# A change to a kernel

A Trainium2 kernel in raw Bass. Each change is traced through the code before it is run; then its result is given, and at the end why.

## The inputs

The reference program's inputs, by name, type and shape:

~~~text
x: float32 [128, 64, 128]
adj: int32 [128, 64, 64]
L0_gnn_W: float32 [128, 128]
L0_gnn_a: float32 [256, 1]
L0_ffn_Wg: float32 [8, 128]
L0_ffn_bg: float32 [8]
L0_ffn_W1: float32 [8, 512, 128]
L0_ffn_b1: float32 [8, 512]
L0_ffn_W2: float32 [8, 128, 512]
L0_ffn_b2: float32 [8, 128]
L1_gnn_weight: float32 [3, 128, 128]
L1_gnn_w_ih: float32 [384, 128]
L1_gnn_w_hh: float32 [384, 128]
L1_gnn_b_ih: float32 [384]
L1_gnn_b_hh: float32 [384]
L1_ffn_gate_w: float32 [128, 16]
L1_ffn_gate_b: float32 [16]
L1_ffn_w1: float32 [16, 128, 256]
L1_ffn_w2: float32 [16, 128, 256]
L1_ffn_w3: float32 [16, 256, 128]
~~~

## The kernel

This version passes the check below. Parts that the changes do not touch are left out, as marked.

~~~python
import concourse.bass as bass
from concourse import mybir
from contextlib import ExitStack
F32 = mybir.dt.float32
BF16 = mybir.dt.bfloat16
I32 = mybir.dt.int32
U32 = mybir.dt.uint32
ALU = mybir.AluOpType
ACT = mybir.ActivationFunctionType
AX = mybir.AxisListType
P = 128
GRAPHS, N, D = 128, 64, 128
TOKENS = GRAPHS * N
NT = TOKENS // P
# ... lines 15 to 24 stand in the diff
E1, H1 = 16, 256
TOPK = 2
LAYERS = 3
REGION = TOKENS + P
ROW = D + 1
class Steps:
    def __init__(self, sem, names):
        self.sem, self.names = sem, names.split()
    def upto(self, name, s):
        return s * len(self.names) + (self.names.index(name) + 1)
def wait(eng, steps, name, s):
    if type(s) is int and s < 0:
        return
    eng.wait_ge(steps.sem, steps.upto(name, s))
def alone(eng, c):
    eng.nop(nofuse=True)
def behind(at, n):
    return type(at.s) is not int or at.s >= n
class At:
    def __init__(self, i, j):
        self.i, self.j = i, j
        self.s = 2 * i + j if type(i) is int else (i * 2 + j if j >= 0 else i * 2 - (-j))
        self.b = j % 2
        k = j // 2
        self.half = i + k if type(i) is int or k >= 0 else i - (-k)
    def back(self, n):
        return self.s - n
def prev(at):
# ... lines 53 to 59 stand in the diff
        def sb(name, shape, dt=F32):
            return ctx.enter_context(nc.sbuf_tensor(name, shape, dt))
        c = Shared()
        c.queue0 = nc.dram_tensor("queue0", (E0 * (REGION + P), ROW), F32, kind="Internal").ap()
        c.queue1 = nc.dram_tensor("queue1", (E1 * (REGION + P), ROW), F32, kind="Internal").ap()
        c.result0 = nc.dram_tensor("result0", (TOPK * TOKENS + 2 * E0 * P, D), F32, kind="Internal").ap()
        c.result1 = nc.dram_tensor("result1", (TOPK * TOKENS + 2 * E1 * P, D), F32, kind="Internal").ap()
        c.x = sb("x_res", [P, NT, D])
        c.ident = sb("ident", [P, P])
        c.before = sb("before", [P, P], BF16)
        c.ones = sb("ones", [P, P], BF16)
        c.iota_e = sb("iota_e", [P, E1 + 1])
        c.region = sb("region", [P, E1 + 1])
        c.carry = sb("carry", [P, E1])
        c.ids = sb("ids", [P, TOPK, NT], I32)
# ... lines 75 to 84 stand in the diff
        c.w_hh = sb("w_hh_sb", [D, 3 * D])
        c.w_agg = sb("w_agg", [D, LAYERS, 3 * D])
        c.b_ih = sb("b_ih_sb", [D, 3])
        c.b_hh = sb("b_hh_sb", [D, 3])
        c.gate1_w = sb("gate1_w_sb", [D, E1])
        c.gate1_b = sb("gate1_b_sb", [P, E1])
        c.filled = ctx.enter_context(nc.semaphore("filled"))
        c.half_made = ctx.enter_context(nc.semaphore("half_made"))
        c.constants_made = ctx.enter_context(nc.semaphore("constants_made"))
        with ExitStack() as stage:
            up = stage.enter_context(nc.sbuf_tensor("w1_sb", [D, E0 * H0], F32))
            down = stage.enter_context(nc.sbuf_tensor("w2_sb", [P, E0 * H0], F32))
            up_b = stage.enter_context(nc.sbuf_tensor("b1_sb", [P, E0 * H0 // P], F32))
            down_b = stage.enter_context(nc.sbuf_tensor("b2_sb", [P, E0 * D], F32))
# ... lines 99 to 104 left out
        with ExitStack() as stage:
            up = stage.enter_context(nc.sbuf_tensor("w12_sb", [D, E1 * 2 * H1], F32))
            down = stage.enter_context(nc.sbuf_tensor("w3_sb", [P, E1 * H1], F32))
            gru_and_routing(nc, c, adj, ((up, w12), (down, w3)))
            experts(nc, c, 1, c.queue1, c.result1, E1, H1 // P, up, down, None, None)
        combine_out(nc, c, out)
class Shared:
    pass
def make_constants(pool, c):
    pool.memset(c.half_neg[:], -0.5).then_inc(c.half_made, 1)
# ... lines 115 to 127 stand in the diff
    pool.wait_ge(c.filled, 2)
    pool.affine_select(out=c.ident[:], in_=c.ident[:], compare_op=ALU.not_equal, fill=1.0,
                       base=0, pattern=[[-1, P]], channel_multiplier=1)
    pool.affine_select(out=c.before[:], in_=c.before[:], compare_op=ALU.is_gt, fill=0.0,
                       base=0, pattern=[[1, P]], channel_multiplier=-1).then_inc(c.constants_made, 1)
    pool.memset(c.pad[:, :, 0:D], 0.0)
    pool.iota(c.pad[:, :, D:ROW].bitcast(I32), pattern=[[P, 2 * E1], [1, 1]],
              base=TOPK * TOKENS, channel_multiplier=1)
# ... lines 136 to 153 left out
        last = v.bn_stats(m.stats[:, t, :], c.x[:, at.s * G + t, :])
# ... lines 155 to 159 left out
        last = v.bn_aggr(m.mv[:, t, :], m.stats[:, t, :])
    last.then_inc(V.sem, 1)
def statistics_3(v, c, m, V, Gs, at):
    wait(v, V, "agg", at.s)
    wait(v, Gs, "shift", at.back(1))
    v.tensor_scalar(m.minus_mean[:], m.mv[:, :, 0], -1.0, None, ALU.mult)
    v.tensor_scalar(m.vare[:], m.mv[:, :, 1], EPS, None, ALU.add).then_inc(V.sem, 1)
def rstd_and_shift(pool, c, m, V, Gs, A, at):
    wait(pool, V, "vare", at.s)
    wait(pool, A, "normed", at.back(1))
    pool.tensor_tensor(m.rstd[:], m.vare[:], c.half_neg[:], ALU.pow).then_inc(Gs.sem, 1)
    wait(pool, Gs, "rstd", at.s)
    pool.tensor_tensor(m.shift[:], m.minus_mean[:], m.rstd[:], ALU.mult).then_inc(Gs.sem, 1)
def normalise(act, c, m, Gs, A, dst, at):
    wait(act, Gs, "shift", at.s)
    for t in range(G):
        last = act.activation(dst[:, t, 0:D], c.x[:, at.s * G + t, :], ACT.Identity,
                              bias=m.shift[:, t:t + 1], scale=m.rstd[:, t:t + 1])
# ... lines 178 to 182 left out
def route_scores(v, r, V, Q, at, experts_n, gate_b):
    s = at.s
    wait(v, Q, "scored", s)
    v.tensor_tensor(r.score[:, :, 0:experts_n], r.ps_score[:, 0:G * experts_n].rearrange("p (t e) -> p t e", t=G),
                    gate_b[:, None, :].to_broadcast([P, G, experts_n]), ALU.add).then_inc(V.sem, 1)
# ... lines 188 to 192 left out
        last = v.max(r.top[b][:, t, :], r.score[:, t, 0:experts_n])
# ... lines 194 to 197 left out
        last = v.max_index(r.where[:, t, :], r.top[b][:, t, :], r.score[:, t, 0:experts_n])
    last.then_inc(V.sem, 1)
def route_hot(v, c, r, V, QR, at, experts_n):
# ... lines 201 to 204 left out
    iota = c.iota_e[:, None, 0:experts_n].to_broadcast([P, G, experts_n])
    for k in range(TOPK):
        v.tensor_tensor(r.hot[k][b][:], iota, bc(r.wheref[:, :, k], experts_n), ALU.is_equal).then_inc(V.sem, 1)
    wait(v, V, "hot1", s)
    wait(v, QR, "ranked", at.back(2))
# ... lines 210 to 213 left out
def route_ranks(v, c, r, V, Q, at, experts_n):
# ... lines 215 to 217 left out
    wait(v, V, "carried", at.back(1))
    v.tensor_tensor(r.rank[:], r.ps_rank[:, 0:G * experts_n].rearrange("p (t e) -> p t e", t=G),
                    carry[:, None, :].to_broadcast([P, G, experts_n]), ALU.add).then_inc(V.sem, 1)
    wait(v, V, "ranked", s)
    v.tensor_tensor(carry, r.ps_rank[:, G * experts_n:(G + 1) * experts_n], carry, ALU.add).then_inc(V.sem, 1)
    for k in range(TOPK):
        v.tensor_tensor(r.pick[k][:], r.hot[k][b][:], r.rank[:], ALU.mult).then_inc(r.picked, 1)
def route_slots(v, r, V, A, at):
    s, b = at.s, at.b
    for k in range(TOPK):
        v.wait_ge(r.picked, s * TOPK + (k + 1))
        v.tensor_reduce(r.slotf[:, k, :], r.pick[k][:], AX.X, ALU.add).then_inc(V.sem, 1)
    wait(v, V, "slot1", s)
    v.tensor_copy(r.slots[b][:], r.slotf[:]).then_inc(V.sem, 1)
    if A:
        wait(v, A, "p1", at.back(1))
    v.tensor_tensor(r.gap[:], r.top[b][:, :, 1], r.top[b][:, :, 0], ALU.subtract).then_inc(V.sem, 1)
def route_vector_3(v, c, r, V, A, at):
    s = at.s
    wait(v, A, "gap_exp", s)
    v.tensor_scalar(r.den[:], r.egap[:], 1.0, None, ALU.add).then_inc(V.sem, 1)
    wait(v, V, "den", s)
    v.reciprocal(c.prob[:, 0, bass.ds(s * G, G)], r.den[:]).then_inc(V.sem, 1)
    wait(v, V, "p0", s)
    v.tensor_tensor(c.prob[:, 1, bass.ds(s * G, G)], r.egap[:], c.prob[:, 0, bass.ds(s * G, G)],
                    ALU.mult).then_inc(V.sem, 1)
def route_tensor(pe, c, r, V, VR, Q, at, experts_n):
    wait(pe, V, "both", at.s)
    wait(pe, VR, "carried", at.back(1))
    for t in range(G + 1):
        cols = r.ps_rank[:, t * experts_n:(t + 1) * experts_n]
# ... lines 249 to 252 left out
def route_buffers(sb, pb, sem, prefix, experts_n):
# ... lines 254 to 259 left out
    r.both = [sb(prefix + f"both{b}", [P, G, experts_n], BF16) for b in range(2)]
# ... lines 261 to 267 left out
    r.rows = [[sb(prefix + f"rows{k}_{b}", [P, G, ROW]) for b in range(2)] for k in range(TOPK)]
# ... lines 269 to 271 left out
def queue_rows(pool, c, r, V, A, queue, at, first=0, last=TOPK * G):
# ... lines 273 to 275 left out
    for k, t in [divmod(m, G) for m in range(first, last)]:
        pool.indirect_dma_start(
            out=queue, out_offset=bass.IndirectOffsetOnAxis(ap=r.slots[at.b][:, k, t:t + 1], axis=0),
            in_=r.rows[k][at.b][:, t, :], in_offset=None).then_inc(r.queued[at.b], 16)
def five_deep(eng, body):
    def step(i, j):
        groups = [At(i, j - lag) for lag in range(5)]
        if type(i) is int:
            groups = [g if 0 <= g.s < NG else None for g in groups]
        body(*groups)
# ... lines 286 to 290 left out
    for n in range(4):
        step(NG // 2, n)
def table_buffers(sb, sem, experts_n):
    b = Shared()
    b.held = sb("t_held", [P, experts_n])
    b.held_i = sb("t_held_i", [P, experts_n], I32)
    b.count_i = sb("t_count_i", [P, experts_n], I32)
    b.count = sb("t_count", [P, experts_n])
# ... lines 299 to 311 stand in the diff
    b.written = sem("t_written")
    b.padded = [sem(f"t_padded{k}") for k in range(2)]
    return b
def tile_table(v, c, b, experts_n):
    count_of = [0]
    def link(instruction):
        count_of[0] += 1
# ... lines 319 to 328 stand in the diff
    link(v.tensor_copy(b.held_i[:], b.held[:]))
    link(v.tensor_scalar(b.count_i[:], b.held_i[:], P.bit_length() - 1, None, ALU.arith_shift_right))
    link(v.tensor_copy(b.count[:], b.count_i[:]))
    link(v.tensor_tensor_scan(b.upto[:, 1:experts_n + 1], b.unit[:], b.count[:], 0.0, ALU.mult, ALU.add))
    link(v.scalar_tensor_tensor(out=b.base[:], in0=b.upto[:], scalar=-float(P),
                                in1=c.region[:, 0:experts_n + 1], op0=ALU.mult, op1=ALU.add))
    link(v.tensor_tensor(b.passed[:], each(b.upto[:, 1:experts_n + 1], experts_n), bc(c.iota_j[:], experts_n),
                         ALU.is_le))
    link(v.tensor_reduce(b.expert[:], b.passed[:], AX.X, ALU.add))
    link(v.tensor_tensor(b.is_it[:], each(c.iota_e[:, 0:experts_n + 1], experts_n + 1),
                         bc(b.expert[:], experts_n + 1), ALU.is_equal))
    link(v.tensor_tensor(b.is_it[:], b.is_it[:], each(b.base[:], experts_n + 1), ALU.mult))
    link(v.tensor_reduce(b.row[:], b.is_it[:], AX.X, ALU.add))
    link(v.scalar_tensor_tensor(out=b.row_i[:], in0=c.iota_j[:], scalar=float(P), in1=b.row[:],
# ... lines 343 to 356 stand in the diff
    eng.dma_start(queue[first:first + per * P, :].rearrange("(u p) r -> p u r", p=P),
                  c.pad[:, experts_n + half * per:experts_n + (half + 1) * per, :]).then_inc(b.padded[half], 16)
    eng.wait_ge(b.carry_made, 1)
    for e in range(half, experts_n, 2):
        at = eng.value_load(c.carry_i[0:1, e:e + 1], min_val=e * REGION, max_val=e * REGION + TOKENS)
        eng.dma_start(queue[bass.ds(at, P), :], c.pad[:, e, :]).then_inc(b.padded[half], 16)
def wait_table(sp, b, experts_n):
    for half in range(2):
        sp.wait_ge(b.padded[half], 16 * (experts_n // 2 + 1))
    sp.wait_ge(b.written, 16 * 2)
def load_share(sp, weights, s, loaded):
    for dst, src in weights:
        share = dst.shape[1] // NG
        sp.dma_start(dst[:, bass.ds(s * share, share)], src[:, bass.ds(s * share, share)]).then_inc(loaded, 16)
def gat_and_routing(nc, c, x, adj, gat_w, gat_wT, gat_a2, gate_w, gate_b, weights, small_weights):
    with ExitStack() as ctx:
        def sb(name, shape, dt=F32):
            return ctx.enter_context(nc.sbuf_tensor("a_" + name, shape, dt))
        def pb(name, shape, dt=F32):
            return ctx.enter_context(nc.psum_tensor("a_" + name, shape, dt))
        def sem(name):
            return ctx.enter_context(nc.semaphore("a_" + name))
# ... lines 379 to 402 left out
        r = route_buffers(sb, pb, sem, "r_", E0)
        table = table_buffers(sb, sem, E0)
        ps_t = pb("ps_t", [P, GN])
        ps_h = pb("ps_h", [P, 2, GN])
# ... lines 407 to 415 left out
        arrived = [sem(f"arrived{b}") for b in range(2)]
# ... lines 417 to 423 left out
        VS = Steps(sem("v_scores"), "ids scores top where wheref hot0 hot1 both")
# ... lines 425 to 433 left out
        def _(sp):
            def load(at, first):
                if not first:
                    sp.wait_ge(arrived[at.b], 32 * at.half)
                    alone(sp, c)
                    wait(sp, VM, "neg", at.back(2))
                    alone(sp, c)
                rows = x[bass.ds(at.s * GN, GN), :]
                sp.dma_start(c.x[:, bass.ds(at.s * G, G), :],
                             rows.rearrange("(t p) d -> p t d", p=P)).then_inc(arrived[at.b], 16)
                sp.dma_start(adj_sb[at.b][:], adj[bass.ds(at.s * GN, GN), :]
                             .rearrange("(t p) d -> p t d", p=P)).then_inc(arrived[at.b], 16)
                if behind(at, 2):
                    load_share(sp, weights, at.back(2), next_loaded)
# ... lines 448 to 466 left out
        def _(pool):
            make_constants(pool, c)
            def body(g0, g1, g2, g3, g4):
                if g4:
                    queue_rows(pool, c, r, VK, AR1, c.queue0, g4, 0, 3)
                if g0:
                    rstd_and_shift(pool, c, norm1, VN1, GN1, AN1, g0)
                if g4:
                    queue_rows(pool, c, r, VK, AR1, c.queue0, g4, 3, 5)
                if g2:
                    rstd_and_shift(pool, c, norm2, VN2, GN2, AN2, g2)
                if g4:
                    queue_rows(pool, c, r, VK, AR1, c.queue0, g4, 5, 8)
            five_deep(pool, body)
        @block.vector
        def _(v):
# ... lines 483 to 489 left out
            def body(g0, g1, g2, g3, g4):
# ... lines 491 to 568 left out
        def _(act):
# ... lines 570 to 572 left out
            def body(g0, g1, g2, g3, g4):
# ... lines 574 to 585 left out
                if g1:
                    wait(act, VA, "centred", g1.s)
                    for q in range(2):
                        rows = slice(q * N, (q + 1) * N)
# ... lines 590 to 617 left out
        def _(pe):
# ... lines 619 to 622 left out
            def body(g0, g1, g2, g3, g4):
# ... lines 624 to 679 left out
def gru_and_routing(nc, c, adj, weights):
    pairs, layers = NG // 2, LAYERS
    with ExitStack() as ctx:
        def sb(name, shape, dt=F32):
            return ctx.enter_context(nc.sbuf_tensor("g_" + name, shape, dt))
        def pb(name, shape, dt=F32):
            return ctx.enter_context(nc.psum_tensor("g_" + name, shape, dt))
        def sem(name):
            return ctx.enter_context(nc.semaphore("g_" + name))
# ... lines 689 to 704 left out
        table = table_buffers(sb, sem, E1)
# ... lines 706 to 715 left out
        arrived = [sem(f"arrived{b}") for b in two]
# ... lines 717 to 727 left out
        QT1, QT2, QT3, QT4 = (Steps(sem(f"q_tail{k}"), n) for k, n in enumerate(("back", "turned", "scored", "ranked")))
# ... lines 729 to 742 left out
        def after(eng, s, u, back=0):
# ... lines 744 to 746 left out
        def after_step(eng, steps, name, u, back=0):
# ... lines 748 to 753 left out
        def _(sp):
            def load(at):
                if type(at.s) is not int or at.s >= 2:
                    sp.wait_ge(arrived[at.b], 32 * at.half)
                    alone(sp, c)
                    wait(sp, VH, "x2", at.back(2))
                    alone(sp, c)
                    wait(sp, VE, "edges", at.back(2))
                    alone(sp, c)
                sp.dma_start(y[at.b][:], results_of(c.result0, at.s)).then_inc(arrived[at.b], 16)
                sp.dma_start(adj_sb[at.b][:], adj[bass.ds(at.s * GN, GN), :]
                             .rearrange("(t p) d -> p t d", p=P)).then_inc(arrived[at.b], 16)
                if behind(at, 2):
                    load_share(sp, weights, at.back(2), next_loaded)
# ... lines 768 to 780 left out
        def _(pool):
            def body(n, has_head, has_run, has_tail):
                late = group(n - 2, 1) if has_tail and (type(n) is not int or n >= 2) else None
                if late:
                    queue_rows(pool, c, r, VK, AT1, c.queue1, late, 0, 4)
                if has_tail:
                    rstd_and_shift(pool, c, tail_norm, VT, GT, AT0, group(n - 1, 0))
                if late:
                    queue_rows(pool, c, r, VK, AT1, c.queue1, late, 4)
                if has_tail:
                    rstd_and_shift(pool, c, tail_norm, VT, GT, AT0, group(n - 1, 1))
                if has_head:
                    rstd_and_shift(pool, c, head_norm, VN, GH, AN, group(n + 1, 0))
                if has_head:
                    rstd_and_shift(pool, c, head_norm, VN, GH, AN, group(n + 1, 1))
                if has_tail:
                    queue_rows(pool, c, r, VK, AT1, c.queue1, group(n - 1, 0))
                if has_tail and not has_run:
                    queue_rows(pool, c, r, VK, AT1, c.queue1, group(n - 1, 1))
            run_steps(pool, body)
        @block.tensor
        def _(pe):
# ... lines 803 to 855 left out
            def body(n, has_head, has_run, has_tail):
# ... lines 857 to 904 left out
        def _(act):
# ... lines 906 to 944 left out
            def body(n, has_head, has_run, has_tail):
                pa = [group(n - 1, b) for b in two] if has_tail else None
                nx = [group(n + 1, b) for b in two] if has_head else None
                order = [(l, b) for l in range(layers) for b in two]
                for k, (l, b) in enumerate(order):
                    if has_run:
                        tok_out(n, l, b)
                    before = (n, *order[k - 1]) if k else (n - 1, *order[-1])
                    if has_run if k else has_tail:
                        gate_z(*before)
                    if k == 5 and has_head and has_run:
                        head(nx[0])
                    if has_run:
                        agg_out(n, l, b)
                    if k == 0 and has_run:
                        head(group(n, 1))
                    if has_run if k else has_tail:
                        new_out(*before)
                    if k == 1 and has_tail and (type(n) is not int or n >= 2):
                        tail_probs(group(n - 2, 1))
                    if k in (2, 3) and has_tail:
                        tail_rows(pa[k - 2])
                    if k in (1, 2) and has_tail:
                        norm_tail(pa[k - 1])
                    if k in (4, 5) and has_head:
                        norm_head(nx[k - 4])
                    if k == 5 and has_tail and not has_head:
                        tail_probs(pa[0])
                    if has_run:
                        gate_r(n, l, b)
                    if k == 5 and has_tail and has_head:
                        tail_probs(pa[0])
                if not has_run and not has_head:
                    tail_probs(pa[1])
                if not has_run and has_head:
                    head(nx[0])
# ... lines 981 to 984 left out
        def _(v):
# ... lines 986 to 989 left out
            def gates_1(n, l, b):
                u = u_of(n, l, b)
                after(v, s_r, u)
                v.scalar_tensor_tensor(out=cand[b][:], in0=ps_hn[b][:], scalar=c.b_hh[:, 2:3], in1=rg[b][:],
                                       op0=ALU.add, op1=ALU.mult).then_inc(VR.sem, 1)
                after_step(v, VR, "reset", u)
                v.tensor_tensor(cand[b][:], ps_n[b][:], cand[b][:], ALU.add).then_inc(VR.sem, 1)
            def gates_2(n, l, b):
# ... lines 998 to 1001 left out
                v.tensor_tensor(rg[b][:], rg[b][:], zg[b][:], ALU.mult).then_inc(VR.sem, 1)
                after_step(v, VR, "scaled", u)
                if l == layers - 1:
                    if type(n) is not int or n >= 1:
                        wait(v, QT1, "back", group(n - 1, b).s)
                v.tensor_tensor(state[l + 1][b][:], rg[b][:], new[b][:], ALU.add).then_inc(VR.sem, 1)
            def add_result(at, k):
                v.wait_ge(arrived[at.b], 32 * at.half + 32)
# ... lines 1010 to 1017 left out
            def make_edges(at):
                v.wait_ge(arrived[at.b], 32 * at.half + 32)
                for q in two:
                    rows = slice(q * N, (q + 1) * N)
# ... lines 1022 to 1024 left out
            def tail_1(at):
                wait(v, QT1, "back", at.s)
                xs = c.x[:, bass.ds(at.s * G, G), :]
                v.tensor_tensor(xs, ps_m[:].rearrange("p (t d) -> p t d", t=G), xs, ALU.add).then_inc(VT.sem, 1)
# ... lines 1029 to 1038 left out
            def body(n, has_head, has_run, has_tail):
                pa = [group(n - 1, b) for b in two] if has_tail else None
                nx = [group(n + 1, b) for b in two] if has_head else None
                for k, (l, b) in enumerate([(l, b) for l in range(layers) for b in two]):
                    if k in (0, 1) and has_tail:
                        tail_1(pa[k])
                    if k == 5 and has_tail and not has_head:
                        route_vector_2(v, c, r, VK, AT2, QT4, pa[1], E1)
                    if has_run:
                        gates_1(n, l, b)
                    if k in (0, 1) and has_tail:
                        tail_2(pa[k])
                        tail_ids(pa[k])
                    if k == 3 and has_tail and not has_run:
                        route_vector_2(v, c, r, VK, AT2, QT4, pa[0], E1)
                    if k in (2, 3) and has_tail:
                        route_vector(v, c, r, VS, QT3, pa[k - 2], E1, c.gate1_b[:], QT4)
                    if k == 4 and has_tail and has_run:
                        route_vector_2(v, c, r, VK, AT2, QT4, pa[0], E1)
                    if k in (4, 5) and has_head:
                        make_edges(nx[k - 4])
                    if k == 5 and has_tail and has_head:
                        route_vector_2(v, c, r, VK, AT2, QT4, pa[1], E1)
                    if has_run:
                        gates_2(n, l, b)
                    if k in (0, 1) and has_head:
                        add_result(nx[0], k)
                    if k == 2 and has_head:
                        head_stats(nx[0])
                        add_result(nx[1], 0)
                    if k == 3 and has_head:
                        add_result(nx[1], 1)
# ... lines 1071 to 1087 stand in the diff
        def pb(name, shape, dt=F32):
# ... lines 1089 to 1256 stand in the diff
                                  scalar=c.prob[:, k, bass.ds(tile, 1)], in1=c.x[:, tile, :],
                                  op0=ALU.mult, op1=ALU.add)
def results_of(result, s):
    return result[bass.ds(s * (TOPK * GN), TOPK * GN), :].rearrange("(t p k) d -> p t k d", p=P, k=TOPK)
def combine_out(nc, c, out):
    buffers = 4
    with ExitStack() as ctx:
        def sem(name):
            return ctx.enter_context(nc.semaphore("o_" + name))
        y = [ctx.enter_context(nc.sbuf_tensor(f"o_y{b}", [P, G, TOPK, D], F32)) for b in range(buffers)]
        arrived = [sem(f"arrived{b}") for b in range(buffers)]
# ... lines 1268 to 1270 left out
        def _(sp):
            def load(s, b):
                sp.dma_start(y[b][:], results_of(c.result1, s)).then_inc(arrived[b], 16)
            def store(s):
                sp.wait_ge(added, s + 1)
                alone(sp, c)
                sp.dma_start(out[bass.ds(s * GN, GN), :].rearrange("(t p) d -> p t d", p=P),
                             c.x[:, bass.ds(s * G, G), :]).then_inc(stored, 16)
# ... lines 1279 to 1288 left out
        def _(act):
            with act.Fori(0, NG // buffers) as i:
                for b in range(buffers):
                    act.wait_ge(arrived[b], (i + 1) * 16)
                    for t in range(G):
                        last = act.activation(y[b][:, t, 1, :], y[b][:, t, 1, :], ACT.Copy,
                                              scale=c.prob[:, 1, bass.ds((i * buffers + b) * G + t, 1)])
                    last.then_inc(scaled, 1)
        @block.vector
        def _(v):
            with v.Fori(0, NG // buffers) as i:
                for b in range(buffers):
                    s = i * buffers + b
                    v.wait_ge(arrived[b], (i + 1) * 16)
# ... lines 1303 to 1308 left out
                    v.tensor_tensor(xs, y[b][:, :, 1, :], xs, ALU.add).then_inc(added, 1)
# ... lines 1310 to 1348 left out
~~~

## The check

Each version is built for the chip and then run in the instruction-level simulator with its race detector on. The run must end, and the outputs must be finite and agree with the reference within bounds. A version can fail by a data race, a semaphore race, a deadlock, NaN or inf, wrong values, a read of memory that it has not written, or a refusal by the build. The simulator fills memory that was never written with NaN and refuses most reads of bytes that still belong to an earlier tile.

## Change 1, to the kernel above

~~~diff
--- before.py
+++ after.py
@@ -15,10 +15,10 @@
 G = 4
 NG = NT // G
 GN = G * P
+PAIR = 2
 UNROLL = 8
 PACK, BITS = 4, 4
-SPAN = PACK + UNROLL
-WORDS = 4
+LEAD = 2
 NEG = -9.0e15
 EPS = 1e-5
 E0, H0 = 8, 512
@@ -53,7 +53,9 @@
     return At(at.i, at.j - 1)
 def tiles_of(experts):
     most = (TOKENS * TOPK - experts) // P + experts
-    return -(-most // UNROLL) * UNROLL
+    return -(-most // 8) * 8
+def words_of(experts):
+    return tiles_of(experts) // PACK
 def program(nc, x, adj, gat_w, gat_wT, gat_a2, gate0_w, gate0_b, w1, b1, w2, b2,
             gnn_wT, w_ihT, w_hhT, b_ih, b_hh, gate1_w, gate1_b, w12, w3, out):
     with ExitStack() as ctx:
@@ -75,10 +77,10 @@
         c.prob = sb("prob", [P, TOPK, NT])
         c.half_neg = sb("half_neg", [P, G])
         c.pad = sb("pad", [P, 2 * E1, ROW])
-        c.iota_j = sb("iota_j", [P, SPAN])
-        c.digit = sb("digit", [P, SPAN])
+        c.iota_j = sb("iota_j", [P, PACK])
+        c.digit = sb("digit", [P, PACK])
         c.tile_row = sb("tile_row", [1, tiles_of(E1)], I32)
-        c.tile_experts = sb("tile_experts", [1, tiles_of(E1) // UNROLL + 1, WORDS], I32)
+        c.tile_words = sb("tile_words", [1, LEAD + words_of(E1) + PACK], I32)
         c.carry_i = sb("carry_i", [1, E1], I32)
         c.gnn_w = sb("gnn_w", [D, LAYERS * D])
         c.w_ih = sb("w_ih_sb", [D, 3 * D])
@@ -115,13 +117,14 @@
     pool.memset(c.ident[:], 0.0).then_inc(c.filled, 1)
     pool.memset(c.before[:], 1.0).then_inc(c.filled, 1)
     pool.memset(c.ones[:], 1.0)
-    for q in range(SPAN):
-        pool.memset(c.digit[:, q:q + 1], float(1 << (BITS * (q % PACK))))
+    for q in range(PACK):
+        pool.memset(c.digit[:, q:q + 1], float(1 << (BITS * q)))
+    pool.memset(c.tile_words[:], 0)
     pool.iota(c.iota_e[:], pattern=[[1, E1 + 1]], base=0, channel_multiplier=0,
               allow_small_or_imprecise_dtypes=True)
     pool.iota(c.region[:], pattern=[[REGION, E1 + 1]], base=0, channel_multiplier=0,
               allow_small_or_imprecise_dtypes=True)
-    pool.iota(c.iota_j[:], pattern=[[1, SPAN]], base=-PACK, channel_multiplier=UNROLL,
+    pool.iota(c.iota_j[:], pattern=[[1, PACK]], base=0, channel_multiplier=PACK,
               allow_small_or_imprecise_dtypes=True)
     for k in range(TOPK):
         pool.iota(c.ids[:, k, :], pattern=[[TOPK * P, NT]], base=k, channel_multiplier=TOPK)
@@ -299,13 +302,13 @@
     b.unit = sb("t_unit", [P, experts_n])
     b.upto = sb("t_upto", [P, experts_n + 1])
     b.base = sb("t_base", [P, experts_n + 1])
-    b.passed = sb("t_passed", [P, SPAN, experts_n])
-    b.is_it = sb("t_is_it", [P, SPAN, experts_n + 1])
-    b.expert = sb("t_expert", [P, SPAN])
-    b.row = sb("t_row", [P, SPAN])
-    b.row_i = sb("t_row_i", [P, SPAN], I32)
-    b.word = sb("t_word", [P, SPAN // PACK])
-    b.word_i = sb("t_word_i", [P, WORDS], I32)
+    b.passed = sb("t_passed", [P, PACK, experts_n])
+    b.is_it = sb("t_is_it", [P, PACK, experts_n + 1])
+    b.expert = sb("t_expert", [P, PACK])
+    b.row = sb("t_row", [P, PACK])
+    b.row_i = sb("t_row_i", [P, PACK], I32)
+    b.word = sb("t_word", [P, 1])
+    b.word_i = sb("t_word_i", [P, 1], I32)
     b.carry_made = sem("t_carry_made")
     b.made = sem("t_made")
     b.step = sem("t_step")
@@ -319,10 +322,9 @@
         instruction.then_inc(b.step, 1)
         v.wait_ge(b.step, count_of[0])
     def each(ap, n):
-        return ap[:, None, :].to_broadcast([P, SPAN, n])
+        return ap[:, None, :].to_broadcast([P, PACK, n])
     v.tensor_copy(c.carry_i[0:1, 0:experts_n], c.carry[0:1, 0:experts_n]).then_inc(b.carry_made, 1)
     v.memset(b.unit[:], 1.0)
-    v.memset(b.word_i[:], 0)
     v.memset(b.upto[:, 0:1], 0.0)
     link(v.scalar_tensor_tensor(out=b.held[:], in0=c.carry[:, 0:experts_n], scalar=float(P - 1),
                                 in1=c.region[:, 0:experts_n], op0=ALU.add, op1=ALU.subtract))
@@ -343,14 +345,15 @@
                                 op0=ALU.mult, op1=ALU.add))
     link(v.tensor_scalar(b.expert[:], b.expert[:], float(experts_n - 1), None, ALU.min))
     link(v.tensor_tensor(b.expert[:], b.expert[:], c.digit[:], ALU.mult))
-    link(v.tensor_reduce(b.word[:], b.expert[:].rearrange("p (w q) -> p w q", q=PACK), AX.X, ALU.add))
-    v.tensor_copy(b.word_i[:, 0:SPAN // PACK], b.word[:]).then_inc(b.made, 1)
+    link(v.tensor_reduce(b.word[:], b.expert[:], AX.X, ALU.add))
+    v.tensor_copy(b.word_i[:], b.word[:]).then_inc(b.made, 1)
 def write_table(eng, c, b, experts_n):
-    rounds = tiles_of(experts_n) // UNROLL
+    words = words_of(experts_n)
     eng.wait_ge(b.made, 1)
-    eng.dma_start(c.tile_row[0:1, 0:rounds * UNROLL].rearrange("o (i k) -> o i k", k=UNROLL),
-                  b.row_i[0:rounds, PACK:SPAN]).then_inc(b.written, 16)
-    eng.dma_start(c.tile_experts[0:1, 0:rounds + 1, :], b.word_i[0:rounds + 1, :]).then_inc(b.written, 16)
+    eng.dma_start(c.tile_row[0:1, 0:words * PACK].rearrange("o (w q) -> o w q", q=PACK),
+                  b.row_i[0:words, :]).then_inc(b.written, 16)
+    eng.dma_start(c.tile_words[0:1, LEAD:LEAD + words].rearrange("o (w q) -> o w q", q=1),
+                  b.word_i[0:words, :]).then_inc(b.written, 16)
 def pad_queues(eng, c, b, queue, experts_n, half):
     per = experts_n // 2
     first = experts_n * REGION + half * per * P
@@ -1071,17 +1074,19 @@
                         head_stats(nx[1])
             run_steps(v, body)
             tile_table(v, c, table, E1)
-class Tile:
+class Pair:
     def __init__(self, i, k):
         self.i, self.k = i + k // UNROLL if k >= 0 or type(i) is int else i - (-(k // UNROLL)), k % UNROLL
-        self.j = self.i * UNROLL + self.k
+        self.s = self.i * UNROLL + self.k
     def done(self, back=0):
-        return self.j + (1 - back) if back <= 1 else self.j - (back - 1)
+        return self.s + (1 - back) if back <= 1 else self.s - (back - 1)
     def first(self, n):
-        return type(self.i) is int and self.j < n
+        return type(self.i) is int and self.s < n
 def experts(nc, c, layer, queue, result, experts_n, chunks, up, down, up_b, down_b):
-    tiles = tiles_of(experts_n)
-    wide = 512
+    pairs = tiles_of(experts_n) // PAIR
+    wide, held_pairs = 512, 4
+    up_lag, down_lag = 2, 4
+    on_act = chunks - 1
     with ExitStack() as ctx:
         def sb(name, shape, dt=F32):
             return ctx.enter_context(nc.sbuf_tensor(f"e{layer}_" + name, shape, dt))
@@ -1089,168 +1094,195 @@
             return ctx.enter_context(nc.psum_tensor(f"e{layer}_" + name, shape, dt))
         def sem(name):
             return ctx.enter_context(nc.semaphore(f"e{layer}_" + name))
-        xq = [sb(f"xq{k}", [P, ROW]) for k in range(UNROLL)]
-        xT = [sb(f"xT{b}", [P, P]) for b in range(2)]
-        up_of = [sb(f"up_of{b}", [P, wide]) for b in range(2)]
-        th = sb("th", [P, H1])
-        gated = [sb(f"gated{b}", [P, H1]) for b in range(2)]
-        hT = [sb(f"hT{b}", [P, chunks * P]) for b in range(4)]
-        ids = [sb(f"ids{k}", [P, 1]) for k in range(UNROLL)]
-        y = [sb(f"y{k}", [P, D]) for k in range(UNROLL)]
+        xq = [sb(f"xq{k}", [P, PAIR, ROW]) for k in range(held_pairs)]
+        xT = [sb(f"xT{b}", [P, PAIR, P]) for b in range(4)]
+        up_of = [sb(f"up_of{b}", [P, PAIR, wide]) for b in range(4)]
+        gate = [sb(f"gate{b}", [P, PAIR, H1]) for b in range(4)] if layer else None
+        hT = [sb(f"hT{b}", [P, PAIR, chunks * P]) for b in range(4)]
+        ids = [sb(f"ids{k}", [P, PAIR, 1]) for k in range(UNROLL)]
+        y = [sb(f"y{k}", [P, PAIR, D]) for k in range(UNROLL)]
         ps_x = [pb(f"ps_x{b}", [P, 512]) for b in range(2)]
-        ps_h = [pb(f"ps_h{b}", [P, wide]) for b in range(2)]
+        ps_h = [pb(f"ps_h{b}", [P, PAIR, wide]) for b in range(2)]
         ps_y = [pb(f"ps_y{b}", [P, 512]) for b in range(2)]
-        arrived = [sem(f"arrived{k}") for k in range(UNROLL)]
-        x_turned, xT_copied, h_made, hT_ready = sem("x_turned"), sem("xT_copied"), sem("h_made"), sem("hT_ready")
-        up_copied, ids_copied = sem("up_copied"), sem("ids_copied")
-        h_tanh, h_gated, y_made, y_copied = sem("h_tanh"), sem("h_gated"), sem("y_made"), sem("y_copied")
+        arrived = [sem(f"arrived{k}") for k in range(held_pairs)]
+        x_turned, xT_copied, ids_copied, up_copied = sem("x_turned"), sem("xT_copied"), sem("ids_copied"), sem("up_copied")
+        h_made, gate_made, hT_act, hT_vec = sem("h_made"), sem("gate_made"), sem("hT_act"), sem("hT_vec")
+        y_made, y_copied = sem("y_made"), sem("y_copied")
         sent = [sem(f"sent{k}") for k in range(UNROLL)]
-        def steps(eng, body, weights_used=False):
+        def steps(eng, body, first_word=0, words=0):
             held = []
             def step(i, k):
-                lagged = [Tile(i, k - lag) for lag in (0, 1, 3)]
-                if weights_used:
-                    for lag, t in zip((0, 1, 3), lagged):
-                        t.held, t.word = held, (k - lag) // PACK + 1
+                now, at_up, at_down = (Pair(i, k - lag) for lag in (0, up_lag, down_lag))
+                if words and k == 0:
+                    at = i * (UNROLL * PAIR // PACK) + first_word
+                    held[:] = nc.values_load_multi_w_load_instructions(
+                        c.tile_words[0:1, bass.ds(at, words)], engines=[eng.engine], min_val=0,
+                        max_val=(1 << (BITS * PACK)) - 1,
+                        skip_runtime_bounds_check_because="expert_of masks what it takes from a word")[1]
+                def expert_of(lag, t):
+                    tile = (k - lag) * PAIR + t
+                    return (held[tile // PACK + LEAD - first_word] >> (BITS * (tile % PACK))) & (experts_n - 1)
                 if type(i) is int:
-                    lagged = [t if 0 <= t.j < tiles else None for t in lagged]
-                body(*lagged, lambda: load_words(i, k))
-            def load_words(i, k):
-                if weights_used and k == 0:
-                    row = c.tile_experts[0:1, bass.ds(i, 1), :].rearrange("p i w -> p (i w)")
-                    held[:] = [nc.values_load_multi_w_load_instructions(
-                        row, engines=[eng.engine], min_val=0, max_val=(1 << (BITS * PACK)) - 1,
-                        skip_runtime_bounds_check_because="expert_of masks what it takes from a word")[1]]
+                    now, at_up, at_down = (p if 0 <= p.s < pairs else None for p in (now, at_up, at_down))
+                body(now, at_up, at_down, expert_of)
             for k in range(UNROLL):
                 step(0, k)
-            with eng.Fori(1, tiles // UNROLL) as i:
+            with eng.Fori(1, pairs // UNROLL) as i:
                 for k in range(UNROLL):
                     step(i, k)
-            for k in range(3):
-                step(tiles // UNROLL, k)
+            for k in range(pairs % UNROLL + down_lag):
+                step(pairs // UNROLL, k)
         block = ctx.enter_context(nc.Block())
         @block.sync
         def _(sp):
-            def load(t):
-                at = sp.value_load(c.tile_row[0:1, bass.ds(t.j, 1)], min_val=0,
-                                   max_val=experts_n * (REGION + P) - P)
-                if not t.first(UNROLL):
-                    sp.wait_ge(ids_copied, t.done(UNROLL))
+            def load(p, rows):
+                if not p.first(held_pairs):
+                    sp.wait_ge(ids_copied, p.done(held_pairs))
                     alone(sp, c)
-                    sp.wait_ge(x_turned, t.done(UNROLL))
-                    alone(sp, c)
-                sp.dma_start(xq[t.k][:], queue[bass.ds(at, P), :]).then_inc(arrived[t.k], 16)
-            for k in range(UNROLL):
-                load(Tile(0, k))
-            with sp.Fori(1, tiles // UNROLL) as i:
-                for k in range(UNROLL):
-                    load(Tile(i, k))
+                for t in range(PAIR):
+                    sp.dma_start(xq[p.k % held_pairs][:, t, :], queue[bass.ds(rows[t], P), :]
+                                 ).then_inc(arrived[p.k % held_pairs], 16)
+            def some(i, first, last):
+                for k in range(first, last, 2):
+                    at = i * (UNROLL * PAIR) + k * PAIR
+                    rows = nc.values_load_multi_w_load_instructions(
+                        c.tile_row[0:1, bass.ds(at, 2 * PAIR)], engines=[sp.engine], min_val=0,
+                        max_val=experts_n * (REGION + P) - P,
+                        skip_runtime_bounds_check_because="the table holds rows of the queue only")[1]
+                    load(Pair(i, k), rows[0:PAIR])
+                    load(Pair(i, k + 1), rows[PAIR:2 * PAIR])
+            some(0, 0, UNROLL)
+            with sp.Fori(1, pairs // UNROLL) as i:
+                some(i, 0, UNROLL)
+            some(pairs // UNROLL, 0, pairs % UNROLL)
         @block.gpsimd
         def _(pool):
-            def send(t0, t1, t3, words):
-                if t3 is None:
-                    return
-                pool.wait_ge(y_copied, t3.done())
-                alone(pool, c)
-                pool.indirect_dma_start(
-                    out=result, out_offset=bass.IndirectOffsetOnAxis(ap=ids[t3.k][:].bitcast(U32), axis=0),
-                    in_=y[t3.k][:], in_offset=None).then_inc(sent[t3.k], 16)
-            steps(pool, send)
+            def body(now, at_up, at_down, expert_of):
+                if at_down:
+                    pool.wait_ge(y_copied, at_down.done())
+                    alone(pool, c)
+                    for t in range(PAIR):
+                        pool.indirect_dma_start(
+                            out=result, out_offset=bass.IndirectOffsetOnAxis(ap=ids[at_down.k][:, t, :].bitcast(U32), axis=0),
+                            in_=y[at_down.k][:, t, :], in_offset=None).then_inc(sent[at_down.k], 16)
+            steps(pool, body)
             for k in range(UNROLL):
-                pool.wait_ge(sent[k], 16 * tiles // UNROLL)
-        def expert_of(t):
-            return (t.held[0][t.word] >> (BITS * (t.k % PACK))) & (experts_n - 1)
+                pool.wait_ge(sent[k], 16 * PAIR * (pairs // UNROLL + (k < pairs % UNROLL)))
         @block.tensor
         def _(pe):
-            def body(t0, t1, t3, words):
-                if t0:
-                    pe.wait_ge(arrived[t0.k], 16 * (t0.i + 1))
-                    if not t0.first(2):
-                        pe.wait_ge(xT_copied, t0.done(2))
-                    pe.transpose(ps_x[t0.k % 2][:, 0:P], xq[t0.k][:, 0:D], c.ident[:]).then_inc(x_turned, 1)
-                if t1:
-                    pe.wait_ge(xT_copied, t1.done())
-                    pe.wait_ge(up_copied, t1.done())
-                    if not t1.first(2):
-                        pe.wait_ge(hT_ready, t1.done(2))
-                    for q in range(wide // P):
-                        last = pe.matmul(ps_h[t1.k % 2][:, q * P:(q + 1) * P],
-                                         up_of[t1.k % 2][:, q * P:(q + 1) * P], xT[t1.k % 2][:],
-                                         start=True, stop=True)
+            def body(now, at_up, at_down, expert_of):
+                if now:
+                    b = now.k % 2
+                    pe.wait_ge(arrived[now.k % held_pairs], now.i * (16 * PAIR * 2) + 16 * PAIR * (now.k // held_pairs + 1))
+                    if not now.first(2):
+                        pe.wait_ge(xT_copied, now.done(2))
+                    for t in range(PAIR):
+                        last = pe.transpose(ps_x[b][:, t * P:(t + 1) * P], xq[now.k % held_pairs][:, t, 0:D], c.ident[:])
+                    last.then_inc(x_turned, 1)
+                if at_up:
+                    b = at_up.k % 2
+                    pe.wait_ge(xT_copied, at_up.done())
+                    pe.wait_ge(up_copied, at_up.done())
+                    if not at_up.first(2):
+                        if layer == 0:
+                            pe.wait_ge(hT_act, at_up.done(2))
+                        pe.wait_ge(hT_vec, at_up.done(2))
+                    for t in range(PAIR):
+                        for q in range(wide // P):
+                            last = pe.matmul(ps_h[b][:, t, q * P:(q + 1) * P],
+                                             up_of[at_up.k % 4][:, t, q * P:(q + 1) * P], xT[at_up.k % 4][:, t, :],
+                                             start=True, stop=True)
                     last.then_inc(h_made, 1)
-                words()
-                if t3:
-                    e3 = expert_of(t3)
-                    pe.wait_ge(hT_ready, t3.done())
-                    if not t3.first(2):
-                        pe.wait_ge(y_copied, t3.done(2))
-                    for q in range(chunks):
-                        last = pe.matmul(ps_y[t3.k % 2][:, 0:D], hT[t3.k % 4][:, q * P:(q + 1) * P],
-                                         down[:, bass.ds(e3 * (chunks * P) + q * P, P)],
-                                         start=(q == 0), stop=(q == chunks - 1))
+                if at_down:
+                    b = at_down.k % 2
+                    if not at_up:
+                        if layer == 0:
+                            pe.wait_ge(hT_act, at_down.done())
+                        pe.wait_ge(hT_vec, at_down.done())
+                    if not at_down.first(2):
+                        pe.wait_ge(y_copied, at_down.done(2))
+                    for t in range(PAIR):
+                        e = expert_of(down_lag, t)
+                        for q in range(chunks):
+                            last = pe.matmul(ps_y[b][:, t * D:(t + 1) * D], hT[at_down.k % 4][:, t, q * P:(q + 1) * P],
+                                             down[:, bass.ds(e * (chunks * P) + q * P, P)],
+                                             start=(q == 0), stop=(q == chunks - 1))
                     last.then_inc(y_made, 1)
-            steps(pe, body, True)
+            steps(pe, body, 0, 4)
         @block.scalar
         def _(act):
-            def body(t0, t1, t3, words):
-                if t0:
-                    act.wait_ge(x_turned, t0.done())
-                    if not t0.first(2):
-                        act.wait_ge(h_made, t0.done(2))
-                    act.activation(xT[t0.k % 2][:], ps_x[t0.k % 2][:, 0:P], ACT.Copy).then_inc(xT_copied, 1)
-                words()
-                if t0 and layer == 1:
-                    act.activation(up_of[t0.k % 2][:], up[:, bass.ds(expert_of(t0) * wide, wide)],
-                                   ACT.Copy).then_inc(up_copied, 1)
-                if t1 and layer == 0:
-                    e1 = expert_of(t1)
-                    act.wait_ge(h_made, t1.done())
-                    if not t1.first(4):
-                        act.wait_ge(y_made, t1.done(4))
-                    for q in range(chunks):
-                        cols = slice(q * P, (q + 1) * P)
-                        last = act.activation(hT[t1.k % 4][:, cols], ps_h[t1.k % 2][:, cols], ACT.Relu,
-                                              bias=up_b[:, bass.ds(e1 * chunks + q, 1)])
-                    last.then_inc(hT_ready, 1)
-                if t1 and layer == 1:
-                    act.wait_ge(h_made, t1.done())
-                    if not t1.first(1):
-                        act.wait_ge(h_gated, t1.done(1))
-                    act.activation(th[:], ps_h[t1.k % 2][:, 0:H1], ACT.Tanh, scale=0.5).then_inc(h_tanh, 1)
-            steps(act, body, True)
+            def turned_out(now):
+                act.wait_ge(x_turned, now.done())
+                act.activation(xT[now.k % 4][:].rearrange("p t d -> p (t d)"), ps_x[now.k % 2][:, 0:PAIR * P],
+                               ACT.Copy).then_inc(xT_copied, 1)
+            def relu_body(now, at_up, at_down, expert_of):
+                if now:
+                    turned_out(now)
+                if at_up:
+                    act.wait_ge(h_made, at_up.done())
+                    if not at_up.first(4):
+                        act.wait_ge(y_made, at_up.done(4))
+                    for t in range(PAIR):
+                        e = expert_of(up_lag, t)
+                        for q in range(on_act):
+                            cols = slice(q * P, (q + 1) * P)
+                            last = act.activation(hT[at_up.k % 4][:, t, cols], ps_h[at_up.k % 2][:, t, cols], ACT.Relu,
+                                                  bias=up_b[:, bass.ds(e * chunks + q, 1)])
+                    last.then_inc(hT_act, 1)
+            def silu_body(now, at_up, at_down, expert_of):
+                if now:
+                    turned_out(now)
+                if at_up:
+                    act.wait_ge(h_made, at_up.done())
+                    act.activation(gate[at_up.k % 4][:], ps_h[at_up.k % 2][:, :, 0:H1], ACT.Silu).then_inc(gate_made, 1)
+                if at_down:
+                    act.wait_ge(y_made, at_down.done())
+                    act.activation(y[at_down.k][:].rearrange("p t d -> p (t d)"), ps_y[at_down.k % 2][:, 0:PAIR * D],
+                                   ACT.Copy).then_inc(y_copied, 1)
+            if layer == 0:
+                steps(act, relu_body, 1, 4)
+            else:
+                steps(act, silu_body)
         @block.vector
         def _(v):
-            def body(t0, t1, t3, words):
-                if t0:
-                    v.wait_ge(arrived[t0.k], 16 * (t0.i + 1))
-                    if not t0.first(UNROLL):
-                        v.wait_ge(sent[t0.k], t0.i * 16)
-                    v.tensor_copy(ids[t0.k][:], xq[t0.k][:, D:ROW]).then_inc(ids_copied, 1)
-                words()
-                if t0 and layer == 0:
-                    if not t0.first(2):
-                        v.wait_ge(h_made, t0.done(2))
-                    v.tensor_copy(up_of[t0.k % 2][:], up[:, bass.ds(expert_of(t0) * wide, wide)]
-                                  ).then_inc(up_copied, 1)
-                if t1 and layer == 1:
-                    v.wait_ge(h_tanh, t1.done())
-                    v.scalar_tensor_tensor(out=gated[t1.k % 2][:], in0=th[:], scalar=1.0, in1=ps_h[t1.k % 2][:, 0:H1],
-                                           op0=ALU.add, op1=ALU.mult).then_inc(h_gated, 1)
-                    v.wait_ge(h_gated, t1.done())
-                    if not t1.first(4):
-                        v.wait_ge(y_made, t1.done(4))
-                    v.scalar_tensor_tensor(out=hT[t1.k % 4][:], in0=gated[t1.k % 2][:], scalar=0.5,
-                                           in1=ps_h[t1.k % 2][:, H1:2 * H1], op0=ALU.mult,
-                                           op1=ALU.mult).then_inc(hT_ready, 1)
-                if t3:
-                    v.wait_ge(y_made, t3.done())
-                    if layer == 0:
-                        e3 = expert_of(t3)
-                        v.tensor_tensor(y[t3.k][:], ps_y[t3.k % 2][:, 0:D], down_b[:, bass.ds(e3 * D, D)],
-                                        ALU.add).then_inc(y_copied, 1)
-                    else:
-                        v.tensor_copy(y[t3.k][:], ps_y[t3.k % 2][:, 0:D]).then_inc(y_copied, 1)
-            steps(v, body, layer == 0)
+            def begin(now, expert_of):
+                v.wait_ge(x_turned, now.done())
+                if not now.first(UNROLL):
+                    v.wait_ge(sent[now.k], now.i * (16 * PAIR))
+                v.tensor_copy(ids[now.k][:], xq[now.k % held_pairs][:, :, D:ROW]).then_inc(ids_copied, 1)
+                for t in range(PAIR):
+                    last = v.tensor_copy(up_of[now.k % 4][:, t, :], up[:, bass.ds(expert_of(0, t) * wide, wide)])
+                last.then_inc(up_copied, 1)
+            def relu_body(now, at_up, at_down, expert_of):
+                if now:
+                    begin(now, expert_of)
+                if at_up:
+                    v.wait_ge(h_made, at_up.done())
+                    for t in range(PAIR):
+                        e = expert_of(up_lag, t)
+                        for q in range(on_act, chunks):
+                            cols = slice(q * P, (q + 1) * P)
+                            last = v.tensor_scalar(hT[at_up.k % 4][:, t, cols], ps_h[at_up.k % 2][:, t, cols],
+                                                   up_b[:, bass.ds(e * chunks + q, 1)], 0.0, ALU.add, ALU.max)
+                    last.then_inc(hT_vec, 1)
+                if at_down:
+                    v.wait_ge(y_made, at_down.done())
+                    for t in range(PAIR):
+                        e = expert_of(down_lag, t)
+                        last = v.tensor_tensor(y[at_down.k][:, t, :], ps_y[at_down.k % 2][:, t * D:(t + 1) * D],
+                                               down_b[:, bass.ds(e * D, D)], ALU.add)
+                    last.then_inc(y_copied, 1)
+            def gated_body(now, at_up, at_down, expert_of):
+                if now:
+                    begin(now, expert_of)
+                if at_up:
+                    v.wait_ge(gate_made, at_up.done())
+                    v.tensor_tensor(hT[at_up.k % 4][:], ps_h[at_up.k % 2][:, :, H1:2 * H1], gate[at_up.k % 4][:],
+                                    ALU.mult).then_inc(hT_vec, 1)
+            if layer == 0:
+                steps(v, relu_body, 0, 6)
+            else:
+                steps(v, gated_body, 2, 4)
 def combine(v, c, y, t, k, g):
     tile = g * G + t
     return v.scalar_tensor_tensor(out=c.x[:, tile, :], in0=y[:, t, k, :],
~~~

### Trace

1. Hunks in order.
- Constants: `PAIR = 2`, `LEAD = 2`; `SPAN` and `WORDS` go.
- `tiles_of` rounds to 8; `words_of` is new.
- `iota_j` and `digit` become [P,4]; `tile_words` [1, LEAD+words+PACK] replaces `tile_experts`.
- `make_constants`: a Pool memset of `tile_words`; iota with base 0, multiplier 4.
- Table buffers shrink to PACK; `word` and `word_i` become [P,1].
- `tile_table` and `write_table`: one word per partition, DMA to `tile_words[LEAD:LEAD+words]`.
- `Tile` becomes `Pair`. `experts` works on two tiles per step with lags 0, 2, 4. New: `xq`×4, `xT`, `up_of`, `gate`, `hT`×4, `ps_h` [P,2,512]×2, semaphores `hT_act`, `hT_vec`, `gate_made`.

2. Counts. E0 is 8, since `E0, H0 = 8, 512`.
- Layer 0: (16384−8)//128+8 = 135, rounded to 136 tiles, 68 pairs, 34 words. The loop runs i=1..7, the tail has 4+4 = 8 steps.
- Layer 1: 127+16 = 143, rounded to 144 tiles, 72 pairs, 36 words. The tail has 4 steps.
- `tile_words` holds 2+36+4 = 42 words.
- PSUM: 2+4+2 = 8 banks, which fits exactly.

3. Word indices. `held` index = tile//4 + 2 − first_word, loaded from i·4 + first_word.
- PE (0,4), lag 4: tile −8..7, index 0..3.
- ACT (1,4), lag 2: tile −4..11, index 0..3.
- DVE layer 0 (0,6): tile −8..15, index 0..5.
- DVE layer 1 (2,4), lag 0: index 0..3.
- Absolute word = 4i + 2 + tile//4, which is tile 16i+tile of the table. The digit `tile % PACK` is non-negative in Python.
- The highest reads are 36+2+4 = 42 for DVE layer 1 at i=9 and 32+6 = 38 for layer 0. Both stay inside 42.
- Words 0, 1 and the tail come from the Pool memset, which lies a whole block before the expert block.
- Is that memset ordered before the `write_table` DMA? It precedes the `affine_select` that increments `constants_made`, and the DMA waits on `b.made` at the end of the stage. The consumers of `constants_made` are left out.
- The largest word is 15·(1+16+256+4096) = 65535, exact in fp32.

4. SP rows. `some` reads `tile_row[i*16 + k*2 : +4]`. The last read for layer 0 is i=8, k=2, giving 132..135, and `write_table` wrote 136 entries. For layer 1 the tail is empty.

5. `xq` reuse and `arrived`.
- Pair s uses slot s%4, with 32 per use and two uses per round.
- The wait `i*64 + 32*(k//4+1)` is 32 for s=0, 64 for s=4 and 96 for s=8.
- A reload waits for `ids_copied ≥ done(4)` = s−3, which is the copy of pair s−4.
- That copy waits on `x_turned ≥ now.done()`, so the PE transposes of s−4 have finished.
- The removed DVE wait on `arrived` is covered through PE's wait followed by `x_turned`.
- The two DMAs sharing `arrived` are only ever waited on at their full sum.

6. `xT[s%4]`, written by ACT. The removed wait was `h_made`. The prior reader is the up matmul of s−4, issued at PE step s−2. ACT waits for `x_turned(s)`, raised by the transpose at step s. The Trainium skill, TensorE: Matmul & The Clock Gate, states that matmuls start and end in program order, so this closes. `up_of[s%4]` on DVE closes through the same `x_turned` wait.

7. `hT` and `ps_h`.
- PE's up(p) waits `hT_vec` and `hT_act` at done(2), which frees `ps_h[b]`.
- Down(s−4) shares a step with up(s−2), whose done(2) wait is exactly pair s−4.
- In tail steps without `at_up`, explicit waits stand.
- DVE writes `hT[p%4]` with no `y_made` wait. The down of p−4 is at PE step p, and up(p) is at step p+2, so `h_made(p)` covers it.
- In layer 1, `gate_made(p)` implies `h_made(p)`, which covers the same write.

8. `gate[p%4]`. ACT rewrites it after `h_made(p)`, which followed `hT_vec ≥ p−1`. The DVE read of p−4 is therefore complete.

9. `y[k]` in layer 1 is now written by ACT, with only `y_made` before it. The earlier reader is the send of pair p−8.
- DVE `begin(p)` waits `sent[k] ≥ i*32` and then raises `up_copied`.
- PE up(p) waits on `up_copied`, and down(p) raises `y_made(p)`.
- That chain orders the send before the ACT write.
- `ids[k]` is read by the send after `y_copied(p)`, through the same chain. `ids_copied` comes from an earlier DVE instruction than `up_copied` in that queue.
- The final `sent` waits for layer 0 are 32·9 for k<4 and 32·8 otherwise, matching 68 pairs.

10. PSUM banks in layer 0. `chunks` = H0//P = 4 by the sizes of `up_b` and `wide`; the call itself is left out. So `on_act` = 3.
- `ps_h[b]` [P,2,512] fp32 is two banks, one per t.
- ACT: `act.wait_ge(h_made, at_up.done())`, then it reads `ps_h[..][:, t, cols]` for q=0..2, columns 0..383 of bank t.
- DVE: `v.wait_ge(h_made, at_up.done())`, then it reads columns 384..511 of the same bank t, on all 128 partitions.
- Does anything order the two? DVE's relu_body never waits on `hT_act`, and ACT never waits on `hT_vec`. ACT's other wait, `y_made ≥ done(4)`, comes from PE.
- Pair 0 at step 2: ACT waits `x_turned ≥ 3` and then `h_made ≥ 1`. DVE waits the same two values. Both then read bank t=0 of `ps_h[0]`.
- The Trainium skill, PSUM — Partial Sum Buffer, states that two engines on one bank and quadrant collide, reads against reads included, even at disjoint columns.
- These accesses are unordered from the first pair onward.

11. PSUM banks in layer 1. ACT's Silu reads `[:, :, 0:H1]`, and DVE reads `H1:2*H1` only after `gate_made`. The next ACT read of that tile follows `h_made(p+2)`, which follows `hT_vec(p)`. `ps_x` and `ps_y` each have one reader plus guarded PE writes. These close.

12. Matmul flags. In `ps_y`, group t=1 starts after group t=0 has stopped, so only bits are cleared and the data stay. The `ps_h` matmuls are single start/stop.

13. SBUF in layer 1, per partition.
- Weights: 32 KiB + 16 KiB. `x_res`: 32 KiB. `pad`: 16.1 KiB.
- New buffers: `xq` 4, `xT` 4, `up_of` 16, `gate` 8, `hT` 8, `y` 8, about 48 KiB.
- With the GRU weights this is near 160 KiB, well below the limit.

14. Operands. `tensor_scalar` has one PSUM input and an SBUF pointer scalar at a dynamic offset. The layer-1 `tensor_tensor` has one PSUM input. Silu is a listed activation. On register limits for six loaded words, the Trainium skill does not say.

15. Deadlock. `begin(p)` needs the send of p−8, which needs `y_copied(p−8)`, issued at step p−4 on DVE or ACT. That is earlier, so no cycle forms.

16. Weighing. Indices, counts, buffer reuse and space close. The one open fault is step 10: ScalarE and VectorE read the same `ps_h` bank with no semaphore between them. It holds for every pair of layer 0, starting with pair 0. The forecast is a PSUM bank conflict reported as a data race. A refusal at build over registers remains a smaller possibility.

Verdict before the run: it fails with a data race (chance of passing: 17 in 100).

### Result

The version failed with a data race.

~~~text
PsumBankConflict: PSUM bank conflict (core 0): Activation READ(e0_ps_h0) and the earlier DVE READ(e0_ps_h0) both use PSUM bank 2, partitions 0-31, and nothing orders them: the earlier instruction is DVE instruction #961 and engine Activation is only synchronized with DVE instructions through #954.
Prior Instruction I-6393 : DVE TensorScalarPtr out=[dt.float32@e0_hT0_set+384:[[1024, 128], [1, 128]]] in=[dt.float32@e0_ps_h0_set+384:[[1024, 128], [1, 128]], dt.float32@b1_sb_set:R[DVE_tmp_6400][[32, 128], [1, 1]], 0] op0=AluOpType.add reverse0=False op1=AluOpType.max reverse1=False apply_transpose=False is_tensor_scalar_addr=False is_scalar_tensor_tensor=False is_tensor_tensor_scan=False negate_second_output=False 
Current Instruction I-5199 : ACT Activation out=[dt.float32@e0_hT0_set:[[1024, 128], [1, 128]]] in=[dt.float32@e0_ps_h0_set:[[1024, 128], [1, 128]], dt.float32@b1_sb_set:R[Activation_tmp_5197][[32, 128], [1, 1]], 1, 0] func=ActivationFunctionType.Relu 
~~~

## Trying a fix

Step 10 found this: the message's `e0_ps_h0`, bank 2, is pair 0's t=0 half. DVE #961 reads from column 384, Activation from column 0, synchronized only through #954. A wait on `hT_act` before DVE's reads orders them and keeps the 3:1 chunk split.

~~~diff
--- before.py
+++ after.py
@@ -1259,4 +1259,5 @@
                 if at_up:
                     v.wait_ge(h_made, at_up.done())
+                    v.wait_ge(hT_act, at_up.done())
                     for t in range(PAIR):
                         e = expert_of(up_lag, t)
~~~

DVE now reads pair p only after ACT's last Relu of p. ACT's next read of those banks follows `h_made(p+2)`, which follows `hT_vec(p)`, so both directions close. ACT's waits for that Relu need only `begin` and outputs that DVE issued earlier, so no cycle forms. Layer 1 already has `gate_made`. No space or count changes. The remaining risk is a later fault hidden until now, in the tail, layer 1 or Silu's values. Chance of passing: 80 in 100.

The patched version passed the check.

The run confirms that the added wait clears the conflict; the patched version was not run on a chip. The patch cures the fault with more order than needed: `hT_act` rises after both tiles, so DVE's t=0 read also waits for ACT's t=1 Relus. It gives up the overlap of the two engines' Relus within a pair. The message names no pair, and `e0_hT0` alone fits every fourth one.

## Why change 1 failed

The rule comes from the Trainium skill, PSUM — Partial Sum Buffer: two engines must not touch one bank and quadrant at the same time, even as readers of disjoint columns. On a chip, reads that overlap in time would bring status 1004 and wrong data. Before the change ACT alone read `ps_h` in layer 0, so one engine's queue kept those reads apart.

The trace in hindsight. The forecast was right, and step 10 decided it. Step 10 took `chunks` = 4 from sizes because the call is left out, and the offset 384 in the message agrees. Its "starting with pair 0" in step 16 fits the message, though the message names no pair. Step 3 left the order of the `tile_words` memset to left-out lines. Step 13 was a rounded estimate; the printed buffers live in the layer-1 expert stage add up to about 156 KiB. The register doubt of steps 14 and 16 is settled, since the build went through. The patched version keeps every line of the change and adds one wait. Its pass bears out the weighing in step 16 that the Relu split was the one open fault.

To carry over. When the evacuation of a PSUM tile is split between ScalarE and VectorE, work out the bank each engine's slice falls in. Slices in one bank and quadrant need semaphores that order the two engines' accesses, directly or through a third engine, even for reads of disjoint columns.
